# A change to a kernel

A Trainium2 kernel in raw Bass. Each change is traced through the code before it is run; then its result is given, and at the end why.

## The kernel

This version passes the check below. Parts that the changes do not touch are left out, as marked.

~~~python
import itertools
import numpy as np
import concourse.bass as bass
from concourse import mybir
from contextlib import ExitStack
def gnn_layers(nc, x_pad, src_t, src_late, dst_t, w_t, We, be, W1, W2, b2, vectors, eps, out):
    fp32 = mybir.dt.float32
    bf16 = mybir.dt.bfloat16
    fp32r = mybir.dt.float32r
    i32 = mybir.dt.int32
    ALU = mybir.AluOpType
    ACT = mybir.ActivationFunctionType
    P = 128
    L, D, _ = W1.shape
    C = D // P
    N = out.shape[0]
    BLOCKS = x_pad.shape[0] // P
    T_PAD = src_t.shape[1]
    EDGES = 32 * N
    WIN, RUN, MARGIN = 32, 4, 16
    PAIR = 16
    WINDOWS = PAIR // RUN
    STEP = 2 * PAIR
    HALF = P // 2
    T = -(-EDGES // P)
    LAST = T - (BLOCKS - 1) * STEP
    assert T_PAD == BLOCKS * STEP and STEP * P == P * EDGES // N
    QUADS = STEP // 4
    EPS = 1e-05
    TAIL = N - (BLOCKS - 1) * P + MARGIN
    WARM = 4
    GAP = 4
    GUARD = 2 * P
    PLACED = HALF + 2 * MARGIN
    table = nc.dram_tensor("node_table", (N, D), fp32, kind="Internal").ap()
    def quads_of(pair, runs, tiles, sizes):
        window = [sum(j >= first for first in runs[1:]) for j in range(tiles)]
        turns = sorted(range(tiles), key=lambda j: (j - runs[window[j]], j))
        ends = np.cumsum(sizes)
        return [[(pair * PAIR + 4 * q + k, pair * PAIR + j, window[j]) for k, j in enumerate(turns[end - size:end])]
                for q, (size, end) in enumerate(zip(sizes, ends))]
    RUNS = list(range(0, PAIR, RUN))
    FULL = quads_of(0, RUNS, PAIR, [4] * 4) + quads_of(1, RUNS, PAIR, [4] * 4)
    PARTS = 2
    PRODUCTS = [(part, b) for part in range(PARTS) for b in range(BLOCKS)]
    SHORT = LAST - PAIR
    SHORT_RUNS = [-(-SHORT * g // WINDOWS) for g in range(WINDOWS)]
    FINAL = quads_of(0, RUNS, PAIR, [4] * 4) + quads_of(1, SHORT_RUNS, SHORT, [SHORT - 6, 3, 2, 1])
    W2_SLOT = STEP - 4
    FINAL[7] = [(W2_SLOT - 2 + k, tile, win) for k, (_, tile, win) in enumerate(FINAL[7])]
    assert all(slot < W2_SLOT for quad in FINAL for slot, _, _ in quad)
    assert len({slot for quad in FINAL for slot, _, _ in quad}) == LAST
    STEPS = [FULL] * (BLOCKS - 1) + [FINAL]
    def pe_quads(l, i):
        if i == BLOCKS - 1:
            return (1, 4)
        return (4, 7) if l == 0 and i < 4 else (1, 4, 7)
    ON_PE = [[{STEPS[i][q][-1][1] for q in pe_quads(l, i)} for i in range(BLOCKS)] for l in range(L)]
    PE_TILES = [[(i, q) for i in range(BLOCKS) for q in pe_quads(l, i)] for l in range(L)]
    BY_TILE = sorted((STEPS[i][q][-1][1], i % 2, i, q) for i, q in PE_TILES[-1])
    COLUMNS = {(i, q): k for k, (_, _, i, q) in enumerate(BY_TILE)}
    assert all(place in COLUMNS for tiles in PE_TILES for place in tiles)
    PE_DONE = [sum(len(tiles) for tiles in PE_TILES[:l]) for l in range(L + 1)]
    def shares_of(l):
        shares, done = {}, -2 if l else -1
        for k, (i, q) in enumerate(PE_TILES[l]):
            due = QUADS * i + q - 2
            places = range(done + 1, due + 1)
            cuts = [len(PRODUCTS) * m // len(places) for m in range(len(places) + 1)]
            for place, a, z in zip(places, cuts, cuts[1:]):
                shares[place] = (k, PRODUCTS[a:z])
                if k > 1:
                    bank_read = PE_TILES[l][k - 2]
                    assert place >= QUADS * bank_read[0] + bank_read[1]
            done = due
        return shares
    SHARES = [shares_of(l) for l in range(L)]
    FROM_X = 4
    LANDINGS = [[[16 * sum(tile not in ON_PE[l][i] for _, tile, _ in quad) for quad in STEPS[i]]
                 for i in range(BLOCKS)] for l in range(L)]
    def tiles_of(quads, h):
        tiles = [t for q in quads[4 * h:4 * h + 4] for t in q]
        windows = [[t for t in tiles if t[2] == win] for win in range(WINDOWS)]
        return tiles, [w[0] for w in windows], [w[-1] for w in windows]
    ctx = ExitStack()
    with ctx:
        def sb(name, shape, dt=fp32):
            return ctx.enter_context(nc.sbuf_tensor(name, shape, dt))
        def sem(name):
            return ctx.enter_context(nc.semaphore(name))
        rows = sb("rows", [P, STEP, D])
        onehot = sb("onehot", [P, 2, PAIR, WIN])
        x_now = sb("x_now", [P, BLOCKS, D])
        table_parts = sb("table_parts", [P, PARTS, BLOCKS, D], fp32r)
        src_bc = sb("src_bc", [P, len(COLUMNS), P], mybir.dt.float16)
        src_cols = sb("src_cols", [P, len(COLUMNS)])
        src_padded = sb("src_padded", [P, PAIR], i32)
        src_onehot = sb("src_onehot", [P, 2, BLOCKS, P], fp32r)
        hT = sb("hT", [P, C, GUARD - MARGIN + BLOCKS * P])
        W1_sb = sb("W1_sb", [P, C, D])
        W2_sb = rows[:, W2_SLOT:W2_SLOT + C, :]
        b2_bc = sb("b2_bc", [P, D])
        be_bc = sb("be_bc", [P, D])
        We_bc = sb("We_bc", [P, D])
        pair_sb = sb("pair_sb", [P, 2, D])
        carry = sb("carry", [P, D])
        u = sb("u", [P, D])
        uT = sb("uT", [P, C, P])
        src_all = sb("src_all", [P, T_PAD], i32)
        def early(c, k, n=T_PAD):
            return hT[:, c, GUARD + k:GUARD + k + n]
        dst_all = early(0, C * P).bitcast(i32)
        w_all = early(1, C * P)
        rest = early(2, C * P)
        starts = early(3, C * P)
        src_rows = hT[0:len(COLUMNS), 0, GUARD:GUARD + P]
        w_parts = sb("w_parts", [P, T_PAD + STEP, 3], bf16)
        w_parts_cur = sb("w_parts_cur", [P, STEP, 3], bf16)
        def onehot_bf(h):
            late = hT[:, h, GUARD - MARGIN + (BLOCKS - 2) * P:GUARD - MARGIN + BLOCKS * P]
            return late.bitcast(bf16).rearrange("p (t n) -> p t n", n=WIN)
        negw_all = sb("negw_all", [P, T_PAD])
        row_all = sb("row_all", [P, T_PAD])
        local_all = sb("local_all", [P, T_PAD])
        cols = sb("cols", [P, 2 * P])
        part = sb("part", [P, 1])
        place_in = sb("place_in", [P, 1])
        target = sb("target", [P, 2 * BLOCKS])
        ident = sb("ident", [P, P])
        place = sb("place", [P, 3, P + PLACED])
        ones = sb("ones", [P, P])
        node = sb("node", [P, BLOCKS])
        mask = sb("mask", [P, BLOCKS])
        mask_lo = sb("mask_lo", [P, BLOCKS])
        bad = sb("bad", [P, 1])
        ok = sb("ok", [P, 1])
        flag = sb("flag", [1, 1], i32)
        pair_w = sb("pair_w", [P, 3, 3])
        w_sum = sb("w_sum", [P, BLOCKS])
        w_sum_cur = sb("w_sum_cur", [P, 1])
        vec = sb("vec", [P, 3, C])
        eps_cur = sb("eps_cur", [P, 1])
        eps1 = sb("eps1", [P, 1])
        stats = sb("stats", [P, C, BLOCKS + 2, 6])
        mv = sb("mv", [P, C, 2])
        eps_col = sb("eps_col", [P, 1])
        std = sb("std", [P, C])
        unread = sb("unread", [P, 1])
        rstd = sb("rstd", [P, C])
        bn_scale = sb("bn_scale", [P, C])
        bn_shift = sb("bn_shift", [P, C])
        bn_bias = sb("bn_bias", [P, C])
        ln_stats = sb("ln_stats", [P, BLOCKS, 6])
        ln_mv = sb("ln_mv", [P, BLOCKS, 2])
        ln_std = sb("ln_std", [P, BLOCKS])
        ln_rstd = sb("ln_rstd", [P, BLOCKS])
        src_one = sb("src_one", [P, 1], i32)
        negw_one = sb("negw_one", [P, 1])
        row_one = sb("row_one", [P, 1])
        onehot_block = rows[:, 2, 0:P]
        def pb(name, shape):
            return ctx.enter_context(nc.psum_tensor(name, shape, fp32))
        We_ps = pb("We_ps", [P, D])
        pair_ps = [pb(f"pair_ps{h}", [P, D]) for h in range(2)]
        uT_ps = pb("uT_ps", [P, C, P])
        h_ps = pb("h_ps", [P, C, P])
        y_ps = [pb(f"y_ps{b}", [P, D]) for b in range(3)]
        cols_ps = y_ps[2][:, P:2 * P]
        node_ps = y_ps[2][:, 2 * P:2 * P + BLOCKS]
        base_ps = h_ps[:, :, :].rearrange("p c n -> p (c n)")[:, 0:T_PAD]
        be_ps = uT_ps[:, :, :].rearrange("p c n -> p (c n)")
        w_ps = h_ps[:, 0, 0:6]
        w_sum_ps = h_ps[:, 0, 8:11]
        def place0(i, n=PLACED):
            return place[:, i % 3, 0:n]
        def place1(i, a, z):
            return place[:, i % 3, P + a:P + z]
        x_loaded = [sem(f"x_loaded{k}") for k in range(BLOCKS // 2)]
        dst_loaded = sem("dst_loaded")
        w_loaded = sem("w_loaded")
        src_loaded = sem("src_loaded")
        be_loaded = sem("be_loaded")
        We_loaded = sem("We_loaded")
        iotas = sem("iotas")
        cleared = sem("cleared")
        prep = sem("prep")
        row_ready = sem("row_ready")
        base_spread = sem("base_spread")
        place_ready = sem("place_ready")
        w_cols_ready = [sem(f"w_cols_ready{h}") for h in range(2)]
        w_onehot_ready = [sem(f"w_onehot_ready{h}") for h in range(2)]
        w_summed = [sem(f"w_summed{h}") for h in range(2)]
        negw_ready = sem("negw_ready")
        w_parts_ready = sem("w_parts_ready")
        w_copied = sem("w_copied")
        bad_counted = sem("bad_counted")
        bad_summed = sem("bad_summed")
        w_shifted = sem("w_shifted")
        w_placed = sem("w_placed")
        w_sum_ready = sem("w_sum_ready")
        src_padded_ready = sem("src_padded_ready")
        src_cols_ready = sem("src_cols_ready")
        src_turned = sem("src_turned")
        src_rows_ready = sem("src_rows_ready")
        src_spread = sem("src_spread")
        src_bc_ready = sem("src_bc_ready")
        consts_ready = sem("consts_ready")
        x_reloaded = [sem(f"x_reloaded{k}") for k in range(BLOCKS // 2)]
        src_onehot_ready = sem("src_onehot_ready")
        tile_gathered = sem("tile_gathered")
        hi_ready = sem("hi_ready")
        lo_ready = sem("lo_ready")
        be_added = sem("be_added")
        W2_loaded = sem("W2_loaded")
        flag_ready = sem("flag_ready")
        We_ready = sem("We_ready")
        staged = sem("staged")
        table_written = sem("table_written")
        params_free = sem("params_free")
        params_loaded = sem("params_loaded")
        landed = [sem(f"landed{q}") for q in range(QUADS)]
        v_ready = [sem(f"v_ready{q}") for q in range(QUADS)]
        quad_summed = [sem(f"quad_summed{q}") for q in range(QUADS)]
        onehot_ready = sem("onehot_ready")
        pair_copied = [sem(f"pair_copied{h}") for h in range(2)]
        carry_copied = sem("carry_copied")
        eps_ready = sem("eps_ready")
        u_scaled = sem("u_scaled")
        u_ready = sem("u_ready")
        block_summed = sem("block_summed")
        uT_copied = sem("uT_copied")
        h_summed = sem("h_summed")
        h_copied = sem("h_copied")
        h_part_summed = sem("h_part_summed")
        h_part_copied = sem("h_part_copied")
        stats_done = sem("stats_done")
        var_ready = sem("var_ready")
        std_ready = sem("std_ready")
        ln_var_ready = sem("ln_var_ready")
        ln_std_ready = sem("ln_std_ready")
        bn_chain = sem("bn_chain")
        bn_ready = sem("bn_ready")
        hr_ready = sem("hr_ready")
        y_summed = sem("y_summed")
        y_added = sem("y_added")
        x_updated = sem("x_updated")
        half_summed = sem("half_summed")
        half_added = sem("half_added")
        half_staged = sem("half_staged")
        ln_chain = sem("ln_chain")
        ln_scaled = sem("ln_scaled")
        ln_ready = sem("ln_ready")
        out_written = sem("out_written")
        slow_cols = sem("slow_cols")
        slow_waited = sem("slow_waited")
        slow_landed = sem("slow_landed")
        slow_chain = sem("slow_chain")
        slow_onehot = sem("slow_onehot")
        slow_summed = sem("slow_summed")
        slow_done = sem("slow_done")
        slow_cleared = sem("slow_cleared")
        slow_u = sem("slow_u")
        def y_stage(b):
            return rows[:, b, :]
        def table_stage(b):
            return rows[:, STEP // 2 + b, :]
        def last_h(c):
            return h_ps[:, 0, :] if c == 0 else y_ps[c - 1][:, 0:P]
        SLOW_SUMS = 8
        def real_rows(b):
            lo = MARGIN if b == 0 else 0
            hi = TAIL if b == BLOCKS - 1 else P
            cuts = [lo, hi] if hi % 16 == 0 else [lo, hi - hi % 16, hi]
            return [(a, z, b * P - MARGIN + a) for a, z in zip(cuts, cuts[1:])]
        WRITES = 16 * sum(len(real_rows(b)) for b in range(BLOCKS))
        PARAMS = 16 * 5
        def landed_count(q, l, i):
            return (sum(step[q] for layer in LANDINGS[:l] for step in layer)
                    + sum(step[q] for step in LANDINGS[l][:i + 1]))
        spread_banks = [y_ps[0], y_ps[1], pair_ps[0]]
        SPREADS = -(-len(COLUMNS) // C)
        ORDER = [BLOCKS - 1] + list(range(BLOCKS - 1))
        MORE_WRITES = WRITES + 16 * len(real_rows(ORDER[-1]))
        HALVES = [slice(0, D // 2), slice(D // 2, D)]
        def y_half(h):
            return y_ps[(BLOCKS - 1 + h) % 3][:, HALVES[h]]
        FEW = 2
        GROUPS = [slice(0, FEW), slice(FEW, C)]
        LAG = 4
        AHEAD = 3
        HR_ORDER = [(m, c) for g in GROUPS for m in range(AHEAD) for c in range(C)[g]]
        HR_ORDER += [(m, c) for m in range(AHEAD, BLOCKS) for c in range(C)]
        def hi_part(k):
            b = ORDER[k]
            nc.scalar.copy(table_parts[:, 0, b, :], table_stage(b)).then_inc(hi_ready, 1)
        def lo_part(engine, ops, k, n, ready):
            b = ORDER[k]
            engine.wait_ge(hi_ready, n + k + 1)
            ops.tensor_tensor(table_parts[:, 1, b, :], table_stage(b), table_parts[:, 0, b, :],
                              ALU.subtract).then_inc(ready, 1)
        x_order = [BLOCKS // 2 - 1] + list(range(BLOCKS // 2 - 1))
        block = ctx.enter_context(nc.Block())
        @block.sync
        def _(sp):
            sp.dma_start(src_all[:, :], src_t).then_inc(src_loaded, 16)
            sp.dma_start(dst_all[:, :], dst_t).then_inc(dst_loaded, 16)
            sp.dma_start(w_all[:, :], w_t).then_inc(w_loaded, 16)
            sp.dma_start(be_bc[:, :], be[0:1, :].to_broadcast([P, D])).then_inc(be_loaded, 16)
            sp.dma_start(We_bc[:, :], We[0:1, :].to_broadcast([P, D])).then_inc(We_loaded, 16)
            x_blocks = x_pad.rearrange("(b p) d -> p b d", p=P)
            for k in x_order:
                sp.dma_start(x_now[:, 2 * k:2 * k + 2, :], x_blocks[:, 2 * k:2 * k + 2, :]).then_inc(x_loaded[k], 16)
            def write_block(b, part=slice(0, D)):
                for a, z, n in real_rows(b):
                    sp.dma_start(table[n:n + z - a, part], rows[a:z, STEP // 2 + b, part]).then_inc(table_written, 16)
            for k, b in enumerate(ORDER):
                sp.wait_ge(staged, k + 1)
                write_block(b)
            for l in range(L):
                sp.wait_ge(params_free, 3 * l + 3)
                sp.dma_start(eps_cur[:, :], eps[l:l + 1, :].to_broadcast([P, 1])).then_inc(params_loaded, 16)
                sp.dma_start(vec[:, :, :], vectors[l:l + 1, :, :, :].rearrange("o p v c -> p (o v) c")).then_inc(params_loaded, 16)
                sp.dma_start(W1_sb[:, :, :], W1[l:l + 1, :, :].rearrange("o (c p) d -> p (o c) d", p=P)).then_inc(params_loaded, 16)
                sp.dma_start(b2_bc[:, :], b2[l:l + 1, :].to_broadcast([P, D])).then_inc(params_loaded, 16)
                sp.dma_start(be_bc[:, :], be[l + 1:l + 2, :].to_broadcast([P, D])).then_inc(params_loaded, 16)
                sp.wait_ge(quad_summed[7], BLOCKS * (l + 1))
                sp.dma_start(W2_sb, W2[l:l + 1, :, :].rearrange("o (c p) d -> p (o c) d", p=P)).then_inc(W2_loaded, 16)
                sp.wait_ge(bn_ready, 2 * l + 2)
                if l == L - 1:
                    for k in x_order:
                        sp.dma_start(x_now[:, 2 * k:2 * k + 2, :],
                                     x_blocks[:, 2 * k:2 * k + 2, :]).then_inc(x_reloaded[k], 16)
                    for k, b in enumerate(ORDER):
                        sp.wait_ge(ln_ready, k + 1)
                        for a, z, n in real_rows(b):
                            sp.dma_start(out[n:n + z - a, :], rows[a:z, b, :]).then_inc(out_written, 16)
                else:
                    sp.dma_start(We_bc[:, :], We[l + 1:l + 2, :].to_broadcast([P, D])).then_inc(We_loaded, 16)
                    for k, b in enumerate(ORDER[:-1]):
                        sp.wait_ge(staged, BLOCKS * (l + 1) + k + 1)
                        write_block(b)
                    sp.wait_ge(half_staged, l + 1)
                    write_block(ORDER[-1], HALVES[0])
                    sp.wait_ge(staged, BLOCKS * (l + 2))
                    write_block(ORDER[-1], HALVES[1])
            sp.wait_ge(table_written, WRITES + (L - 1) * MORE_WRITES)
            sp.wait_ge(out_written, WRITES)
        @block.gpsimd
        def _(pool):
            nc.gpsimd.iota(cols[:, :], [[1, 2 * P]], base=0, channel_multiplier=0,
                           allow_small_or_imprecise_dtypes=True)
            nc.gpsimd.iota(part[:, :], [[0, 1]], base=0, channel_multiplier=1,
                           allow_small_or_imprecise_dtypes=True)
            nc.gpsimd.iota(node[:, :], [[P, BLOCKS]], base=-MARGIN, channel_multiplier=1,
                           allow_small_or_imprecise_dtypes=True)
            nc.gpsimd.iota(starts[:, :], [[HALF, 2 * BLOCKS], [0, PAIR]], base=0, channel_multiplier=0,
                           allow_small_or_imprecise_dtypes=True).then_inc(iotas, 1)
            nc.gpsimd.memset(hT[:, :, 0:GUARD], 0.0).then_inc(cleared, 1)
            def gather_quad(q, l, i, source, places):
                for slot, tile, _ in STEPS[i][q]:
                    if tile in ON_PE[l][i]:
                        continue
                    t = STEP * i + tile
                    nc.gpsimd.indirect_dma_start(
                        rows[:, slot, :], None, source,
                        bass.IndirectOffsetOnAxis(places[:, t:t + 1], 0)).then_inc(landed[q], 16)
            pool.wait_ge(src_loaded, 16)
            pool.wait_ge(src_padded_ready, 1)
            for q in range(FROM_X):
                gather_quad(q, 0, 0, x_pad[:, :], src_padded)
            pool.wait_ge(flag_ready, 1)
            slow = pool.value_load(flag[0:1, 0:1], min_val=0, max_val=1)
            def layer_begins(l):
                pool.wait_ge(table_written, MORE_WRITES * l + WRITES)
                pool.wait_ge(x_updated, BLOCKS * l + 1)
            with pool.If(slow == 0):
                for l in range(L):
                    layer_begins(l)
                    for i in range(BLOCKS):
                        for q in range(FROM_X if l == 0 and i == 0 else 0, QUADS):
                            if i == 0 and q == QUADS // 2:
                                pool.wait_ge(lo_ready, BLOCKS * (l + 1))
                            pool.wait_ge(quad_summed[q], BLOCKS * l + i + 1)
                            gather_quad(q, l, i, table[:, :], src_all)
            with pool.Else():
                for q in range(FROM_X):
                    pool.wait_ge(landed[q], landed_count(q, 0, 0))
                for l in range(L):
                    layer_begins(l)
                    with pool.Fori(0, T) as t:
                        pool.wait_ge(slow_cols, T * l + t + 1)
                        pool.sem_inc(slow_waited, 1)
                        nc.gpsimd.indirect_dma_start(
                            rows[:, 0, :], None, table[:, :],
                            bass.IndirectOffsetOnAxis(src_one[:, 0:1], 0)).then_inc(slow_landed, 16)
                    pool.nop()
        @block.scalar
        def _(act):
            def move_parts(step, h):
                nc.scalar.copy(w_parts_cur[:, h * PAIR:(h + 1) * PAIR, :],
                               w_parts[:, STEP * step + h * PAIR:STEP * step + (h + 1) * PAIR, :]).then_inc(w_cols_ready[h], 1)
            def keep_consts():
                nc.scalar.copy(cols_ps, cols[:, 0:P])
                nc.scalar.copy(node_ps, node[:, :]).then_inc(consts_ready, 1)
            act.wait_ge(iotas, 1)
            keep_consts()
            act.wait_ge(be_loaded, 16)
            nc.scalar.copy(be_ps, be_bc[:, :])
            act.wait_ge(We_loaded, 16)
            nc.scalar.copy(We_ps[:, :], We_bc[:, :]).then_inc(We_ready, 1)
            act.wait_ge(src_turned, 1)
            nc.scalar.copy(src_rows, y_ps[1][0:len(COLUMNS), 0:P]).then_inc(src_rows_ready, 1)
            def keep_spread(m):
                act.wait_ge(src_spread, m + 1)
                k, z = C * m, min(C * m + C, len(COLUMNS))
                nc.scalar.copy(src_bc[:, k:z, :].rearrange("q b p -> q (b p)"),
                               spread_banks[m % 3][:, 0:(z - k) * P]).then_inc(src_bc_ready, 1)
            def copy_w(b):
                act.wait_ge(w_summed[0], b + 2)
                act.wait_ge(w_summed[1], b + 2)
                for h in range(2):
                    nc.scalar.mul(pair_w[:, h, :], w_ps[:, 3 * h:3 * h + 3], -1.0).then_inc(w_copied, 1)
            def next_w(b):
                act.wait_ge(w_copied, 2 * b)
                nc.scalar.copy(pair_w[:, 2, :], pair_w[:, 1, :]).then_inc(w_shifted, 1)
                act.wait_ge(w_shifted, b)
                copy_w(b)
            for m in range(3):
                keep_spread(m)
            for k in range(BLOCKS):
                act.wait_ge(staged, k + 1)
                hi_part(k)
                if k + 3 < SPREADS:
                    keep_spread(k + 3)
            for loaded in x_loaded:
                act.wait_ge(loaded, 16)
            def scale_u(n, i):
                act.wait_ge(block_summed, n + 1)
                nc.scalar.activation(u[:, :], x_now[:, i, :], ACT.Identity, scale=eps1[:, 0:1]).then_inc(u_scaled, 1)
            def slow_scale_u(n, i):
                act.wait_ge(block_summed, n + 1)
                nc.scalar.copy(w_sum_cur[:, :], w_sum[:, bass.ds(i, 1)])
                nc.scalar.activation(u[:, :], x_now[:, bass.ds(i, 1), :].rearrange("p o d -> p (o d)"),
                                     ACT.Identity, scale=eps1[:, 0:1]).then_inc(u_scaled, 1)
            def copy_pair(h, n, summed, value):
                act.wait_ge(block_summed, n + 1)
                act.wait_ge(summed, value)
                nc.scalar.copy(pair_sb[:, h, :], pair_ps[h][:, :]).then_inc(pair_copied[h], 1)
            def finish_block(n):
                act.wait_ge(block_summed, n + 2)
                act.wait_ge(h_summed, n + 1)
                nc.scalar.copy(uT[:, :, :], uT_ps[:, :, :]).then_inc(uT_copied, 1)
            def finish_h(n, i):
                act.wait_ge(h_summed, n + 2)
                at = P * i + GUARD - MARGIN
                for c in range(C):
                    last = nc.scalar.activation(hT[:, c, at:at + P], h_ps[:, c, :], ACT.Identity,
                                                bias=vec[:, 0, c:c + 1])
                last.then_inc(h_copied, 1)
            def slow_finish_h(n, i):
                act.wait_ge(h_summed, n + 2)
                for c in range(C):
                    last = nc.scalar.activation(
                        hT[:, c:c + 1, bass.ds(P * i + GUARD - MARGIN, P)].rearrange("p o n -> p (o n)"),
                        h_ps[:, c, :], ACT.Identity, bias=vec[:, 0, c:c + 1])
                last.then_inc(h_copied, 1)
            act.wait_ge(flag_ready, 1)
            slow = act.value_load(flag[0:1, 0:1], min_val=0, max_val=1)
            def layer_begins(l):
                act.wait_ge(params_loaded, PARAMS * (l + 1))
                nc.scalar.activation(eps1[:, :], eps_cur[:, :], ACT.Identity, bias=1.0).then_inc(eps_ready, 1)
                act.wait_ge(eps_ready, l + 1)
            def edges(l):
                for i in range(BLOCKS):
                    n = BLOCKS * l + i
                    if 0 < i:
                        copy_pair(1, n - 1, quad_summed[7], n + 1)
                    if l == 0:
                        if 0 < i:
                            next_w(i)
                        else:
                            act.wait_ge(w_parts_ready, 1)
                            move_parts(0, 0)
                            move_parts(0, 1)
                            copy_w(0)
                        if i < BLOCKS - 1:
                            move_parts(i + 1, 0)
                            move_parts(i + 1, 1)
                    if 0 < i:
                        finish_block(n - 1)
                        nc.scalar.copy(carry[:, :], pair_sb[:, 1, :]).then_inc(carry_copied, 1)
                    scale_u(n, i)
                    copy_pair(0, n, quad_summed[3], n + 2)
                    if 0 < i:
                        finish_h(n - 1, i - 1)
                copy_pair(1, n, quad_summed[7], n + 2)
                finish_block(n)
                act.wait_ge(h_copied, n + 1)
                nc.scalar.activation(unread[:, :], eps_col[:, :], ACT.Sqrt)
            def slow_edges(l):
                act.wait_ge(src_loaded, 16)
                act.wait_ge(negw_ready, 1)
                with act.Fori(0, T) as t:
                    act.wait_ge(slow_done, T * l + t + 1)
                    nc.scalar.copy(src_one[:, :], src_all[:, bass.ds(t, 1)])
                    nc.scalar.copy(row_one[:, :], row_all[:, bass.ds(t, 1)])
                    nc.scalar.copy(negw_one[:, :], negw_all[:, bass.ds(t, 1)]).then_inc(slow_cols, 1)
                with act.Fori(0, BLOCKS) as i:
                    n = BLOCKS * l + i
                    slow_scale_u(n, i)
                    finish_block(n)
                    slow_finish_h(n, i)
            def dense(l):
                def std_of(g):
                    f = GROUPS[g]
                    act.wait_ge(var_ready, C * l + f.stop)
                    nc.scalar.activation(std[:, f], mv[:, f, 1], ACT.Sqrt, bias=eps_col[:, 0:1]).then_inc(std_ready, 1)
                def bn_relu(b, c):
                    at = GUARD - MARGIN + P * b
                    nc.scalar.activation(hT[:, c, at:at + P], hT[:, c, at:at + P], ACT.Relu,
                                         bias=bn_bias[:, c:c + 1], scale=bn_scale[:, c:c + 1]).then_inc(hr_ready, 1)
                def bn_relus(m):
                    for k, (place, c) in enumerate(HR_ORDER):
                        if place == m or m == 0 and place < AHEAD:
                            if k == 0:
                                std_of(0)
                                act.wait_ge(bn_ready, 2 * l + 1)
                            if k == FEW * (AHEAD - 1):
                                std_of(1)
                            if k == FEW * AHEAD:
                                act.wait_ge(bn_ready, 2 * l + 2)
                            bn_relu(ORDER[place], c)
                def prepare_layer():
                    act.wait_ge(We_loaded, 16 * (l + 2))
                    nc.scalar.copy(We_ps[:, :], We_bc[:, :]).then_inc(We_ready, 1)
                relu_places = [0] + list(range(AHEAD, BLOCKS))
                if l == L - 1:
                    def ln_std_of(k):
                        b = ORDER[k]
                        act.wait_ge(ln_var_ready, k + 1)
                        nc.scalar.activation(ln_std[:, b:b + 1], ln_mv[:, b, 1:2], ACT.Sqrt,
                                             bias=eps_col[:, 0:1]).then_inc(ln_std_ready, 1)
# ... lines 543 to 546 left out
                    for k in range(BLOCKS - LAG, BLOCKS):
                        ln_std_of(k)
                else:
                    def keep_block(k):
                        b = ORDER[k]
                        act.wait_ge(y_added, BLOCKS * l + k + 1)
                        nc.scalar.activation(x_now[:, b, :], y_stage(b), ACT.Relu,
                                             scale=mask[:, b:b + 1]).then_inc(x_updated, 1)
                        act.wait_ge(staged, BLOCKS * (l + 1) + k + 1)
                        hi_part(k)
# ... lines 557 to 579 left out
        def _(dve):
            done = [0]
            def then_wait(ins):
                done[0] += 1
                ins.then_inc(prep, 1)
                dve.wait_ge(prep, done[0])
            nc.vector.memset(ones[:, :], 1.0)
            nc.vector.memset(eps_col[:, :], EPS)
            nc.vector.memset(pair_w[:, :, :], 0.0)
            nc.vector.memset(w_sum[:, :], 0.0)
            nc.vector.memset(w_parts[:, T_PAD:, :], 0.0)
            for s in w_summed + quad_summed + pair_copied + [carry_copied, block_summed, uT_copied, h_summed,
                                                             h_copied, slow_done, x_updated]:
# ... lines 593 to 606 left out
            def window_begins(a, z, run):
                first = base_ps[:, a:z].rearrange("p (r k) -> p r k", k=run)[:, :, 0:1]
                return first.to_broadcast([P, (z - a) // run, run])
            def local_of(a, z, run):
                return nc.vector.tensor_tensor(
                    local_all[:, a:z].rearrange("p (r k) -> p r k", k=run),
                    row_all[:, a:z].rearrange("p (r k) -> p r k", k=run), window_begins(a, z, run), ALU.subtract)
            local_of(0, whole, RUN)
            for g, (a, z) in enumerate(zip(SHORT_RUNS, SHORT_RUNS[1:] + [T_PAD - whole])):
                last = local_of(whole + a, whole + z, z - a)
            then_wait(last)
# ... lines 618 to 620 left out
            def make_onehot(to, at, tiles):
                return nc.vector.tensor_tensor(
                    to, cols_ps[:, 0:WIN].unsqueeze(1).to_broadcast([P, tiles, WIN]),
                    local_all[:, at:at + tiles].unsqueeze(2).to_broadcast([P, tiles, WIN]), ALU.is_equal)
            def make_src_onehot(l, k):
                at = COLUMNS[PE_TILES[l][k]]
                nc.vector.tensor_tensor(
                    src_onehot[:, k % 2, :, :], node_ps.unsqueeze(2).to_broadcast([P, BLOCKS, P]),
                    src_bc[:, at:at + 1, :].to_broadcast([P, BLOCKS, P]),
                    ALU.is_equal).then_inc(src_onehot_ready, 1)
            def make_place(i):
                nc.vector.tensor_scalar(place0(i, P), cols_ps, target[:, 2 * i:2 * i + 1], None, ALU.is_equal)
                nc.vector.tensor_scalar(place1(i, 0, PLACED), cols_ps[:, 0:PLACED], target[:, 2 * i + 1:2 * i + 2], None,
                                        ALU.is_equal).then_inc(place_ready, 1)
            for _, group in itertools.groupby(BY_TILE, key=lambda place: place[:2]):
# ... lines 636 to 638 left out
                assert [place[2] for place in places] == list(range(i, i + 2 * steps, 2))
            nc.vector.tensor_scalar(ident[:, :], cols[:, 0:P], part[:, 0:1], None,
                                    ALU.is_equal).then_inc(src_cols_ready, 1)
            dve.wait_ge(bad_summed, 1)
# ... lines 643 to 656 left out
            then_wait(last)
            then_wait(nc.vector.tensor_tensor(target[:, :], target[:, :], starts[:, 0:T_PAD:PAIR], ALU.subtract))
            def w_onehots(b):
                for h in range(2):
                    dve.wait_ge(w_summed[h], b + 1)
                    make_onehot(onehot_bf(h), STEP * b + h * PAIR, PAIR).then_inc(w_onehot_ready[h], 1)
            def keep_w(b):
                dve.wait_ge(w_placed, b + 1)
                return nc.vector.tensor_reduce(w_sum[:, b:b + 1], w_sum_ps, mybir.AxisListType.X, ALU.add)
# ... lines 666 to 675 left out
            def first_parts():
                for k in range(BLOCKS):
                    lo_part(dve, nc.vector, k, 0, lo_ready)
            def split_w():
                left = negw_all
                for k in range(3):
                    then_wait(nc.vector.tensor_copy(w_parts[:, 0:T_PAD, k], left[:, :]))
                    if k < 2:
                        then_wait(nc.vector.tensor_tensor(rest[:, :], left[:, :], w_parts[:, 0:T_PAD, k], ALU.subtract))
                        left = rest
                dve.sem_inc(w_parts_ready, 1)
            def messages(q, l, i):
                dve.wait_ge(landed[q], landed_count(q, l, i))
                if l == 0 and i == 0 and q < FROM_X:
                    for slot, tile, _ in STEPS[i][q]:
                        if tile not in ON_PE[l][i]:
# ... lines 692 to 704 left out
            def finish_u(n, weight, ready):
                dve.wait_ge(u_scaled, n + 1)
                return nc.vector.scalar_tensor_tensor(u[:, :], We_ps[:, :], weight, u[:, :],
                                                      ALU.mult, ALU.add).then_inc(ready, 1)
            def block_stats(n, i):
                dve.wait_ge(h_copied, n + 1)
                for c in range(C):
                    last = nc.vector.bn_stats(stats[:, c, bass.ds(i, 1), :].rearrange("p o s -> p (o s)"),
                                              hT[:, c:c + 1, bass.ds(P * i, P)].rearrange("p o n -> p (o n)"))
                return last
            def late_stats(slot, a, z):
                for c in range(C):
                    last = nc.vector.bn_stats(stats[:, c, slot, :], hT[:, c, a:z])
                return last
            def mean_and_variance(l, c):
                dve.wait_ge(stats_done, C * l + c + 1)
                nc.vector.bn_aggr(mv[:, c, :], stats[:, c, 2:BLOCKS + 2, :].rearrange("p s k -> p (s k)"),
                                  ).then_inc(var_ready, 1)
            def bn_scales(l, g):
                f = GROUPS[g]
                dve.wait_ge(std_ready, 2 * l + g + 1)
                nc.vector.reciprocal(rstd[:, f], std[:, f]).then_inc(bn_chain, 1)
                dve.wait_ge(bn_chain, 3 * (2 * l + g) + 1)
                dve.wait_ge(params_loaded, PARAMS * (l + 1))
                nc.vector.tensor_tensor(bn_scale[:, f], rstd[:, f], vec[:, 1, f], ALU.mult).then_inc(bn_chain, 1)
                dve.wait_ge(bn_chain, 3 * (2 * l + g) + 2)
                nc.vector.tensor_tensor(bn_shift[:, f], mv[:, f, 0], bn_scale[:, f], ALU.mult).then_inc(bn_chain, 1)
                dve.wait_ge(bn_chain, 3 * (2 * l + g) + 3)
                nc.vector.tensor_tensor(bn_bias[:, f], vec[:, 2, f], bn_shift[:, f], ALU.subtract).then_inc(bn_ready, 1)
            def kept_stats(i):
                for c in range(C):
                    last = nc.vector.bn_stats(stats[:, c, i, :], hT[:, c, P * i:P * (i + 1)])
                return last
            def edge_step(l, i):
                n = BLOCKS * l + i
                for h in range(2):
                    dve.wait_ge(quad_summed[4 * h + 3], n + 1)
                    tiles = SHORT if i == BLOCKS - 1 and h == 1 else PAIR
                    make_onehot(onehot[:, h, 0:tiles, :], STEP * i + h * PAIR, tiles).then_inc(onehot_ready, 1)
                    for q in range(4 * h, 4 * h + 4):
                        messages(q, l, i)
                        if q in pe_quads(l, i):
                            k = PE_TILES[l].index((i, q)) + 2
                            if k < len(PE_TILES[l]):
                                make_src_onehot(l, k)
                        if q == 0 and l == 0 and i == 0:
                            first_parts()
                            split_w()
                            w_onehots(0)
                            make_place(0)
                        if q == 1 and l == 0 and i == 0:
                            dve.wait_ge(src_bc_ready, SPREADS)
                            make_src_onehot(l, 0)
                        if q == 2 and l == 0 and i == 0:
                            make_src_onehot(l, 1)
                        if q == 3 and l == 0:
                            keep_w(i).then_inc(w_sum_ready, 1)
                            dve.wait_ge(w_sum_ready, i + 1)
                        if q == 4 and i > 2:
                            dve.wait_ge(h_copied, n)
                            kept_stats(i - 1)
                        if q == 5 and i < BLOCKS - 1 and l == 0:
                            w_onehots(i + 1)
                        if q == (6 if i < BLOCKS - 1 else 4):
                            finish_u(n, w_sum[:, i:i + 1], u_ready)
                        if q == 6 and i < BLOCKS - 1:
                            dve.wait_ge(block_summed, n + 1)
                            make_place(i + 1)
                        if q == 7 and i == BLOCKS - 1:
                            dve.wait_ge(h_copied, n + 1)
                            kept_stats(i)
# ... lines 776 to 779 left out
            def layer_begins(l):
                dve.wait_ge(x_updated, BLOCKS * l + 1)
                dve.wait_ge(We_ready, l + 1)
                dve.wait_ge(consts_ready, l + 1)
            def edges(l):
# ... lines 785 to 790 left out
                for c in range(C):
                    if c < C - 1:
                        dve.wait_ge(h_part_summed, (C - 1) * l + c + 1)
                    else:
                        dve.wait_ge(h_summed, BLOCKS * l + BLOCKS + 1)
                    nc.vector.tensor_scalar(
                        hT[:, c, GUARD - MARGIN + (BLOCKS - 1) * P:GUARD - MARGIN + BLOCKS * P], last_h(c),
                        vec[:, 0, c:c + 1], None, ALU.add).then_inc(h_part_copied if c < C - 1 else h_copied, 1)
                    if c < C - 1:
                        dve.wait_ge(h_part_copied, (C - 1) * l + c + 1)
                    else:
                        dve.wait_ge(h_copied, BLOCKS * l + BLOCKS + 1)
                    if c == FEW:
# ... lines 804 to 808 left out
            def slow_edges(l):
# ... lines 810 to 821 left out
                with dve.Fori(0, T) as t:
# ... lines 823 to 829 left out
                    for b in range(BLOCKS):
                        m = BLOCKS * (T * l + t) + b
                        dve.wait_ge(slow_chain, k0 + 2 + b)
                        nc.vector.tensor_scalar(onehot_block, cols[:, 0:P], float(P * b), row_one[:, 0:1],
                                                ALU.add, ALU.is_equal).then_inc(slow_onehot, 1)
                        dve.wait_ge(slow_summed, m + 1)
# ... lines 836 to 855 left out
            def dense(l):
                def add_b2(k, b):
                    dve.wait_ge(y_summed, BLOCKS * l + k + 1)
                    nc.vector.tensor_tensor(y_stage(b), y_ps[k % 3][:, :], b2_bc[:, :], ALU.add).then_inc(y_added, 1)
                    dve.wait_ge(y_added, BLOCKS * l + k + 1)
                def add_b2_half(b, h):
                    summed, added = (half_summed, half_added) if h == 0 else (y_summed, y_added)
                    count = l + 1 if h == 0 else BLOCKS * (l + 1)
                    dve.wait_ge(summed, count)
                    nc.vector.tensor_tensor(y_stage(b)[:, HALVES[h]], y_half(h), b2_bc[:, HALVES[h]],
                                            ALU.add).then_inc(added, 1)
                    dve.wait_ge(added, count)
                if l == L - 1:
                    def ln_second(k, b):
                        dve.wait_ge(ln_std_ready, k + 1)
                        nc.vector.reciprocal(ln_rstd[:, b:b + 1], ln_std[:, b:b + 1]).then_inc(ln_scaled, 1)
                        dve.wait_ge(ln_scaled, k + 1)
                        nc.vector.tensor_scalar(y_stage(b), table_stage(b), ln_mv[:, b, 0:1], ln_rstd[:, b:b + 1],
                                                ALU.subtract, ALU.mult).then_inc(ln_ready, 1)
                    for k, b in enumerate(ORDER):
                        if k < BLOCKS - 1:
                            add_b2(k, b)
                        else:
                            add_b2_half(b, 0)
                            add_b2_half(b, 1)
# ... lines 881 to 889 left out
                    ln_second(BLOCKS - 1, ORDER[-1])
                else:
                    for k, b in enumerate(ORDER):
                        if k < BLOCKS - 1:
                            add_b2(k, b)
                            nc.vector.scalar_tensor_tensor(table_stage(b), y_stage(b), 0.0, be_bc[:, :],
                                                           ALU.max, ALU.add).then_inc(staged, 1)
                        else:
                            for h, f in enumerate(HALVES):
                                add_b2_half(b, h)
                                nc.vector.scalar_tensor_tensor(
                                    table_stage(b)[:, f], y_stage(b)[:, f], 0.0, be_bc[:, f],
                                    ALU.max, ALU.add).then_inc(staged if h else half_staged, 1)
                        if k:
                            lo_part(dve, nc.vector, k - 1, BLOCKS * (l + 1), lo_ready)
# ... lines 905 to 918 left out
        def _(pe):
            pe.wait_ge(row_ready, 1)
            nc.tensor.matmul(base_ps, ones[0:1, :], row_all[0:1, :], start=True, stop=True).then_inc(base_spread, 1)
            pe.wait_ge(bad_counted, 1)
            nc.tensor.matmul(pair_ps[1][:, 0:1], ones[:, :], bad[:, :], start=True, stop=True).then_inc(bad_summed, 1)
            pe.wait_ge(src_cols_ready, 1)
            nc.tensor.matmul(y_ps[1][0:len(COLUMNS), 0:P], src_cols[:, :], ident[:, :],
                             start=True, stop=True).then_inc(src_turned, 1)
            pe.wait_ge(src_rows_ready, 1)
            def spread_src(m):
                if m >= 3:
                    pe.wait_ge(src_bc_ready, m - 2)
                for k in range(C * m, min(C * m + C, len(COLUMNS))):
                    last = nc.tensor.matmul(spread_banks[m % 3][:, k % C * P:(k % C + 1) * P],
                                            ident[0:len(COLUMNS), k:k + 1].to_broadcast([len(COLUMNS), P]), src_rows,
                                            start=True, stop=True)
                last.then_inc(src_spread, 1)
# ... lines 936 to 953 left out
            def place_w(b):
                pe.wait_ge(w_copied, 2 * b + 2)
                pe.wait_ge(place_ready, b + 1)
                nc.tensor.matmul(w_sum_ps, place0(b, P), pair_w[:, 0, :], start=True, stop=False, skip_group_check=True)
                if b:
                    nc.tensor.matmul(w_sum_ps[0:PLACED - HALF, :], place1(b - 1, HALF, PLACED), pair_w[:, 2, :],
                                     start=False, stop=False, skip_group_check=True)
                nc.tensor.matmul(w_sum_ps[HALF:P, :], place1(b, 0, HALF), pair_w[:, 1, :],
                                 start=False, stop=True, skip_group_check=True).then_inc(w_placed, 1)
            def sum_quad(q, l, i):
                h, quad = q // 4, STEPS[i][q]
                _, firsts, lasts = tiles_of(STEPS[i], h)
                pe.wait_ge(v_ready[q], BLOCKS * l + i + 1)
                for t in quad:
                    slot, tile, win = t
                    last = nc.tensor.matmul(pair_ps[h][WIN * win:WIN * (win + 1), :],
                                            onehot[:, h, tile - h * PAIR, :], rows[:, slot, :],
                                            start=t in firsts, stop=t in lasts)
                last.then_inc(quad_summed[q], 1)
            def edge_step(l, i):
                n = BLOCKS * l + i
                final = i == BLOCKS - 1
                for q in range(QUADS):
# ... lines 977 to 980 left out
                    if 0 < i:
                        if q == 0:
                            open_block(n - 1, l, i - 1, True)
                            add_first_pair(n - 1, i - 1)
                        if q == (1 if final else 2):
                            close_block(n - 1, i - 1)
                        if q == 3:
                            product_h(n - 1, l, i - 1)
                    gather_share(l, QUADS * i + q)
                    if q == 0 and l == 0 and i == 0:
                        sum_w(0)
                    if q == 1 and l == 0:
                        place_w(i)
                    if q == 5 and final:
                        open_block(n, l, i, True)
                        add_first_pair(n, i)
                    if q == 6 and not final and l == 0:
                        sum_w(i + 1)
            def gather_share(l, place):
# ... lines 1000 to 1028 left out
            def add_first_pair(n, i):
                pe.wait_ge(pair_copied[0], n + 2)
                for c in range(C):
                    f = slice(c * P, (c + 1) * P)
                    nc.tensor.matmul(uT_ps[:, c, 0:PLACED], pair_sb[:, 0, f], place0(i),
                                     start=False, stop=False, skip_group_check=True)
            def close_block(n, i):
                pe.wait_ge(pair_copied[1], n + 2)
                for c in range(C):
                    last = nc.tensor.matmul(uT_ps[:, c, HALF:P], pair_sb[:, 1, c * P:(c + 1) * P], place1(i, 0, HALF),
                                            start=False, stop=True, skip_group_check=True)
                last.then_inc(block_summed, 1)
            def product_h(n, l, i=None, apart=False):
# ... lines 1042 to 1046 left out
                for c in range(C):
                    for k in range(C):
                        last = nc.tensor.matmul(last_h(c) if apart else h_ps[:, c, :],
                                                W1_sb[:, k, c * P:(c + 1) * P], uT[:, k, :],
                                                start=(k == 0), stop=(k == C - 1))
# ... lines 1052 to 1055 left out
            def idle_products(to, times):
                for _ in range(times):
                    nc.tensor.matmul(to, src_onehot[:, 0, 0, :], table_parts[:, 0, 0, :], start=True, stop=True)
            pe.wait_ge(flag_ready, 1)
            slow = pe.value_load(flag[0:1, 0:1], min_val=0, max_val=1)
            def edges(l):
                if l == 0:
                    pe.wait_ge(src_bc_ready, SPREADS)
                gather_share(l, -1)
                for i in range(BLOCKS):
                    edge_step(l, i)
                idle_products(y_ps[0][:, :], GAP)
                close_block(BLOCKS * l + i, i)
                idle_products(y_ps[0][:, :], GAP)
                product_h(BLOCKS * l + i, l, i, apart=True)
            def slow_edges(l):
                with pe.Fori(0, T) as t:
                    for b in range(BLOCKS):
                        pe.wait_ge(slow_onehot, BLOCKS * (T * l + t) + b + 1)
                        nc.tensor.matmul(y_ps[0][:, :], onehot_block, rows[:, 1, :],
                                         start=True, stop=True).then_inc(slow_summed, 1)
                with pe.Fori(0, BLOCKS) as i:
                    open_block(BLOCKS * l + i, l, i, False)
                    product_h(BLOCKS * l + i, l)
            def dense(l):
                idle_products(uT_ps[:, :, :].rearrange("p c n -> p (c n)"), WARM)
                pe.wait_ge(W2_loaded, 16 * (l + 1))
                for k, (m, c) in enumerate(HR_ORDER[:-C]):
                    if m < 3 and c == 0:
                        if m + 1 < C - 1:
                            pe.wait_ge(h_part_copied, (C - 1) * l + m + 2)
                        else:
                            pe.wait_ge(h_copied, BLOCKS * (l + 1) + 1)
                    if m < AHEAD:
                        pe.wait_ge(hr_ready, C * BLOCKS * l + k + 1)
                    elif c == 0:
                        pe.wait_ge(hr_ready, C * (BLOCKS * l + m + 1))
                    if m >= 3 and c == 0:
                        pe.wait_ge(y_added, BLOCKS * l + m - 2)
                    at = GUARD - MARGIN + P * ORDER[m]
# ... lines 1096 to 1101 left out
                for h, f in enumerate(HALVES):
                    pe.wait_ge(y_added, BLOCKS * (l + 1) - 3 + h)
                    for c in range(C):
                        last = nc.tensor.matmul(y_half(h), hT[:, c, at:at + P], W2_sb[:, c, f],
                                                start=(c == 0), stop=(c == C - 1))
                    last.then_inc(y_summed if h else half_summed, 1)
                pe.wait_ge(y_summed, BLOCKS * (l + 1))
                pe.sem_inc(params_free, 1)
# ... lines 1110 to 1117 left out
def kernel(**inputs):
    import concourse.bacc as bacc
    from concourse.bass_utils import run_bass_kernel_spmd
    P, STEP, MARGIN = 128, 32, 16
    x = np.asarray(inputs["x"])
    N, D = x.shape
# ... lines 1124 to 1126 left out
    def padded(a, size, fill, before=0):
        out = np.full((size,) + a.shape[1:], fill, a.dtype)
        out[before:before + a.shape[0]] = a
        return out
    def by_tile(a, fill):
        return np.ascontiguousarray(padded(a, edges, fill).reshape(-1, P).T)
    We, be, W1, b1, gamma, beta, W2, b2, eps = (
        np.asarray(inputs["L0_gnn_" + k]) for k in ("We", "be", "W1", "b1", "gamma", "beta", "W2", "b2", "eps"))
    L = W1.shape[0]
# ... lines 1136 to 1150 left out
    args = [nc.dram_tensor(name, a.shape, mybir.dt.from_np(a.dtype), kind="ExternalInput").ap()
            for name, a in arrays.items()]
    out = nc.dram_tensor("out", (N, D), mybir.dt.float32, kind="ExternalOutput").ap()
# ... lines 1154 to 1157 left out
~~~

## The check

Each version is built for the chip and then run in the instruction-level simulator with its race detector on. The run must end, and the outputs must be finite and agree with the reference within bounds. A version can fail by a data race, a semaphore race, a deadlock, NaN or inf, wrong values, a read of memory that it has not written, or a refusal by the build. The simulator fills memory that was never written with NaN and refuses most reads of bytes that still belong to an earlier tile.

## Change 1, to the kernel above

~~~diff
--- before.py
+++ after.py
@@ -54,7 +54,9 @@
     def pe_quads(l, i):
         if i == BLOCKS - 1:
             return (1, 4)
-        return (4, 7) if l == 0 and i < 4 else (1, 4, 7)
+        if l == 0 and i < 4:
+            return (3, 7) if i % 2 else (4, 7)
+        return (1, 3, 5, 7) if i % 2 else (1, 4, 7)
     ON_PE = [[{STEPS[i][q][-1][1] for q in pe_quads(l, i)} for i in range(BLOCKS)] for l in range(L)]
     PE_TILES = [[(i, q) for i in range(BLOCKS) for q in pe_quads(l, i)] for l in range(L)]
     BY_TILE = sorted((STEPS[i][q][-1][1], i % 2, i, q) for i, q in PE_TILES[-1])
@@ -122,13 +124,13 @@
         negw_all = sb("negw_all", [P, T_PAD])
         row_all = sb("row_all", [P, T_PAD])
         local_all = sb("local_all", [P, T_PAD])
-        cols = sb("cols", [P, 2 * P])
+        cols = sb("cols", [P, P])
         part = sb("part", [P, 1])
         place_in = sb("place_in", [P, 1])
         target = sb("target", [P, 2 * BLOCKS])
         ident = sb("ident", [P, P])
         place = sb("place", [P, 3, P + PLACED])
-        ones = sb("ones", [P, P])
+        ones = early(0, C * P + T_PAD, P)
         node = sb("node", [P, BLOCKS])
         mask = sb("mask", [P, BLOCKS])
         mask_lo = sb("mask_lo", [P, BLOCKS])
@@ -347,7 +349,7 @@
             sp.wait_ge(out_written, WRITES)
         @block.gpsimd
         def _(pool):
-            nc.gpsimd.iota(cols[:, :], [[1, 2 * P]], base=0, channel_multiplier=0,
+            nc.gpsimd.iota(cols[:, :], [[1, P]], base=0, channel_multiplier=0,
                            allow_small_or_imprecise_dtypes=True)
             nc.gpsimd.iota(part[:, :], [[0, 1]], base=0, channel_multiplier=1,
                            allow_small_or_imprecise_dtypes=True)
~~~

### Trace

1. Hunks in order.
 - `pe_quads`: odd steps other than the final one move to quads (3, 7) in layer 0 for i < 4, and to (1, 3, 5, 7) elsewhere. This touches `ON_PE`, `PE_TILES`, `COLUMNS`, `SHARES`, `LANDINGS`, `src_bc`, `src_cols` and the spreads.
 - `cols`: the width falls from 2P to P.
 - `ones`: its own tensor becomes a view of `hT[:, 0, ...]`.
 - The iota of `cols` shrinks to match.

2. The sizes are not printed. BLOCKS = 8, C = 4, N = 1000 fit the printed asserts: T = 250, LAST = 26, SHORT = 10, T_PAD = 256. The final sizes [4, 3, 2, 1] then fill 26 distinct slots. These values are used below as an inference.

3. Do the table asserts hold? The last tiles of quads 1, 3, 4, 5, 7 are 13, 15, 28, 29, 31; the final step's q4 ends at tile 24. `BY_TILE` groups by tile and parity: 13 even {0,2,4,6}, 13 odd {1,3,5,7}, 15 odd {1,3,5}, 24 {7}, 28 even {0,2,4,6}, 29 odd {1,3,5}, 31 even {0,2,4,6}, 31 odd {1,3,5}. Every group has stride 2, so `list(range(i, i + 2 * steps, 2))` matches. There are 26 columns against 23. Layer 0's (1,3) and (3,3) are in the later layers' set, so `place in COLUMNS` holds.

4. Does `assert place >= QUADS * bank_read[0] + bank_read[1]` hold? Layer 0:
 - k=2 (1,3) has places 6..9, bank read at 4.
 - k=8 (4,1) has 30..31 against 27; k=9 has 32..34 against 31.
 - k=12 (5,3) has 40..41 against 39; k=13 (5,5) has 42..43 against 41; k=14 has 44..45 against 43; k=15 (6,1) has 46..47 against 45.
 - The last, k=19 (7,4), has 56..58 against 55.
 Later layers: k=0 uses place -1; (1,1) has 6..7 against 4; (1,3) has 8..9 against 7; (1,5) has 10..11 against 9; (1,7) has 12..13 against 11; (2,1) has 14..15 against 13. No range is empty, and all pass.

5. Can the later share of (i,5) deadlock? Its last share runs at PE q=3, after `product_h(n - 1, ...)`. That product needs ACT's `finish_block(n - 1)`, fed by `close_block` at q=2, `pair_copied[1]` and the earlier u. None of these printed inputs comes from DVE at q >= 4 of the same step. The one-hot for k is made by `make_src_onehot(l, k)` after `messages` of k-2, here quad (i,1), while the PE share begins at q=2. The producer is therefore earlier on DVE. Quad 3's tile finishes at q=1, ahead of its reader. `gather_share` and `messages` are partly left out; their bank waits are not guessed.

6. Do slots and counts follow? `LANDINGS` and `gather_quad` both test `ON_PE`, so quads 3 and 5 of odd steps expect 48 and get three DMAs. A DVE write of their rows is guarded by `dve.wait_ge(quad_summed[4 * h + 3], n + 1)`; the Trainium skill's TensorE page states that matmuls complete in program order, so quads 3 and 5 are covered. The next DMA waits `quad_summed[q]`. `FROM_X` concerns only step 0, whose layer-0 quads are unchanged.

7. What of the seventh spread? SPREADS goes 6 to 7. Columns 24..25 go to `spread_banks[0]`, `y_ps[0]`, with 256 fp32, inside a bank. `pe.wait_ge(src_bc_ready, m - 2)` at m=6 asks 4 copies, so the copy of m=3 out of that bank is done. ACT reaches `keep_spread(6)` at k=3 because `k + 3 < SPREADS`. PE and DVE wait for `SPREADS`. The calls of `spread_src` are left out. `src_cols` transposes to 26 partitions, within 32.

8. Does space fit? `src_bc` gains 3*256 = 768 bytes and `src_cols` 12; `cols` and `ones` return 512 each. The total falls by 244 bytes before padding.

9. Is `ones` safe in `hT`? It covers columns 1024..1151 of 1264. `dst_all` ends at 1024, `src_rows` at 384, and the GpSimd memset at 256, so those are disjoint. `onehot_bf(0)` covers 1008..1263 and does overlap. Does DVE overwrite it while PE reads? The printed readers are the `base_ps` matmul and the `bad` matmul; the latter signals `bad_summed`, and `dve.wait_ge(bad_summed, 1)` precedes `w_onehots(0)`. The earlier matmul completes before it. ACT's `hT` blocks come later still. The DVE memset precedes `row_ready`, which PE waits for. Dtype fp32 and start partition 0 are unchanged.

10. Does any reader need `cols` beyond P? The printed ones take `cols[:, 0:P]` or `cols_ps`, with PLACED = 96. `slow_edges` is partly left out.

11. At layer end the last tile's parity changes (k=19 or 25, slot 1). `idle_products` into `y_ps[0]` follows `v_ready[7]`, after DVE read both final tiles, so parity does not matter.

12. No fault is found. The riskiest new access is `ones` under `onehot_bf(0)`, closed by `dve.wait_ge(bad_summed, 1)`. A pass is forecast, with the left-out gather lines as the remaining doubt.

Verdict before the run: it passes the check (chance of passing: 83 in 100).

### Result

The version passed the check.

## Why change 1 passed

A near version was refused by the build:

~~~text
AssertionError: ran out of SBUF while allocating tensor stats (dt.float32[128, 4, 12, 6]); need 1152B, have 1084B (base=228260, top=229344)
  line 1156, in kernel: gnn_layers(nc, *args, out)
  line 146, in gnn_layers: stats = sb("stats", [P, C, BLOCKS + 2, 6])
  line 90, in sb: return ctx.enter_context(nc.sbuf_tensor(name, shape, dt))
~~~

From that version to this one:

~~~diff
--- before.py
+++ after.py
@@ -125,5 +125,5 @@
         row_all = sb("row_all", [P, T_PAD])
         local_all = sb("local_all", [P, T_PAD])
-        cols = sb("cols", [P, 2 * P])
+        cols = sb("cols", [P, P])
         part = sb("part", [P, 1])
         place_in = sb("place_in", [P, 1])
@@ -131,5 +131,5 @@
         ident = sb("ident", [P, P])
         place = sb("place", [P, 3, P + PLACED])
-        ones = sb("ones", [P, P])
+        ones = early(0, C * P + T_PAD, P)
         node = sb("node", [P, BLOCKS])
         mask = sb("mask", [P, BLOCKS])
@@ -350,5 +350,5 @@
         @block.gpsimd
         def _(pool):
-            nc.gpsimd.iota(cols[:, :], [[1, 2 * P]], base=0, channel_multiplier=0,
+            nc.gpsimd.iota(cols[:, :], [[1, P]], base=0, channel_multiplier=0,
                            allow_small_or_imprecise_dtypes=True)
             nc.gpsimd.iota(part[:, :], [[0, 1]], base=0, channel_multiplier=1,
~~~

The place most easily broken is SBUF space. The message prints `stats` as [128, 4, 12, 6], so C = 4, BLOCKS = 10 and T_PAD = 320.

The new `pe_quads` makes 33 columns instead of 29. `src_bc` grows by 4 × 256 = 1024 bytes and `src_cols` by 16, before any padding. The near version already had these quads, with `cols` at 2P and `ones` as its own tensor. It had 1084 bytes where `stats` needs 1152.

`cols = sb("cols", [P, P])` and `ones = early(0, C * P + T_PAD, P)` return 512 bytes each, so 2108 are free at `stats` and 956 after it. The tensors behind `stats` need 532 unpadded. One saving alone would leave 444, which by this sum is too little (not run).

The reuse of `hT` is sound. `ones` covers columns 1088 to 1215 of plane 0, just past `dst_all`. Its printed reading matmuls precede the product behind `act.wait_ge(h_summed, n + 2)` in `finish_h`, which guards ACT's later writes there. The TensorE skill page states that matmuls complete in program order. Printed reads of `cols` stay within P. The deciding rule, that every tensor must fit in the remaining SBUF, comes from the message.

On a chip. No chip run of this version is shown, and a pass in the simulator leaves that open.

The trace in hindsight. The forecast was right. Step 9 asked the right question, but step 8 missed the tight limit. Step 2's "BLOCKS = 8" was a marked guess; the message gives 10.

False in consequence:
- Step 3, "26 columns against 23": 33 against 29; its groups stop at step 7, but run on to steps 8 and 9, still with stride 2.
- Step 4, "The last, k=19 (7,4), has 56..58 against 55": it is k=26 (9,4), with 72..74 against 71, which still passes.
- Step 7, "SPREADS goes 6 to 7": 8 to 9, the last in `pair_ps[0]`; "26 partitions, within 32": 33.
- Step 8, "falls by 244 bytes": it rises by 16, before padding.
- Step 9, "columns 1024..1151 of 1264": 1088 to 1215 of 1520; "`dst_all` ends at 1024": 1088; "does overlap": `onehot_bf(0)` starts at 1264, so step 12's "`ones` under `onehot_bf(0)`" falls too.
- Step 11, "k=19 or 25, slot 1": 26 or 32, slot 0; parity is unchanged.

Step 6's "quads 3 and 5 of odd steps expect 48" fails for quad 5 of layer 0's steps 1 and 3 and for quad 3 of the final step, which is odd; these expect 64. The left-out gather lines passed this check.

To carry over. When a change adds columns to a per-tile SBUF buffer, derive the sizes and add up all allocations through the last one. When space is regained by a view into another tensor, list that tensor's other users of those columns and the wait that puts them after the view's last read.
